# A change to a kernel

A Trainium2 kernel in raw Bass. Each change is traced through the code before it is run; then its result is given, and at the end why.

## The inputs

The reference program's inputs, by name, type and shape:

~~~text
x: float32 [32, 32, 512]
ctx_1024: float32 [32, 257, 512]
L0_xattn_Wq: float32 [512, 512]
L0_xattn_bq: float32 [512]
L0_xattn_Wk: float32 [512, 512]
L0_xattn_bk: float32 [512]
L0_xattn_Wv: float32 [512, 512]
L0_xattn_bv: float32 [512]
L0_xattn_Wo: float32 [512, 512]
L0_xattn_bo: float32 [512]
L0_xattn_raw_thresholds: float32 [16, 1, 1]
L0_attn_Wq: float32 [2, 8, 512, 64]
L0_attn_Wk: float32 [2, 8, 512, 64]
L0_attn_Wv: float32 [2, 8, 512, 64]
L0_attn_Wg: float32 [2, 512, 512]
L0_attn_Wo: float32 [2, 512, 512]
L0_attn_gn_scale: float32 [2, 512]
L0_attn_gn_bias: float32 [2, 512]
L0_attn_ln1_scale: float32 [2, 512]
L0_attn_ln1_bias: float32 [2, 512]
L0_attn_ln2_scale: float32 [2, 512]
L0_attn_ln2_bias: float32 [2, 512]
L0_attn_ffn_w1: float32 [2, 512, 2048]
L0_attn_ffn_w2: float32 [2, 2048, 512]
L0_ffn_router_w: float32 [8, 512]
L0_ffn_w_gate: float32 [8, 1024, 512]
L0_ffn_w_up: float32 [8, 1024, 512]
L0_ffn_w_down: float32 [8, 512, 1024]
~~~

## The kernel

This version passes the check below. Parts that the changes do not touch are left out, as marked.

~~~python
from contextlib import ExitStack
import numpy as np
import concourse.bass as bass
from concourse import mybir
F32 = mybir.dt.float32
F32R = mybir.dt.float32r
I32 = mybir.dt.int32
U32 = mybir.dt.uint32
ALU = mybir.AluOpType
ACT = mybir.ActivationFunctionType
AX = mybir.AxisListType
P = 128
D = 512
DC = D // P
NB, S = 32, 32
TOK = NB * S
NT = TOK // P
BPT = P // S
SK = 257
SKE = SK + 1
XH = 16
XD = D // XH
HPC = P // XD
L, H, E = 2, 8, 64
F = 2048
FC = F // P
# ... lines 27 to 32 stand in the diff
TAB_AT, WQ_AT, XN_AT = 53632, 71232, 169536
WS = 4
NE, HID = 8, 1024
GT = P
NG = (2 * TOK - NE) // GT + NE
PIECES = 6
TURN_AT = 6
NGE = NG + NG % 2
ROUTE = 3 * P + NE + NE * NE + NGE + NE * (TOK // GT) + 2 * NT + 1
NEG_HUGE = -3.0e38
INV_SQRT_XD = float(1.0 / np.sqrt(np.float32(XD)))
PARTS = [(0, 0), (0, 1), (1, 0)]
VEC = {"bq": 0, "bk": 4, "bv": 8, "thr": 12, "head": 16}
NVEC = 20
def r(ap):
    return ap.bitcast(F32)
def wait_alone(eng, semaphore, value):
    value = eng.compute_val(value)
# ... lines 51 to 53 left out
    for _ in range(n):
        nc.tensor.matmul(bk[:, 0:P], ident[:, :], ident[:, :], start=True, stop=True)
def products(nc, out, terms, lhs, rhs, start=True):
    steps = [(t, a, b) for t in terms for a, b in PARTS]
    for n, (t, a, b) in enumerate(steps):
        last = nc.tensor.matmul(out, lhs(t, a), rhs(t, b), start=start and n == 0, stop=n == len(steps) - 1)
    return last
class Ahead:
    def __init__(self, nc, at):
        def sb(name, shape, dt=F32):
            return nc.alloc_sbuf_tensor_at(name, shape, dt, offset=self.at[name])
# ... lines 65 to 67 left out
        self.wq, self.wk, self.wv = (sb(n, [P, 2, DC, D], F32R) for n in ("r_wq", "r_wk", "r_wv"))
# ... lines 69 to 90 left out
def build(nc, a, out, dbg=None):
    with ExitStack() as whole:
        def holder(stack):
            def sb(name, shape, dt=F32):
                return stack.enter_context(nc.sbuf_tensor(name, shape, dt))
            return sb
        taken = []
        def sem(name):
            taken.append(nc.alloc_semaphore(name))
            return taken[-1]
# ... lines 101 to 105 left out
        bank = [whole.enter_context(nc.psum_tensor(f"bank{i}", [P, 512], F32)) for i in range(8)]
        X_AT = -(-nc.sbuf_base // 32) * 32
        X = keep("X", [P, NT, D])
        ident = keep("ident", [P, P])
        vec = keep("vec", [P, NVEC])
# ... lines 111 to 117 left out
        if dbg != "x1":
            route = Route(nc, keep)
            experts = Experts()
            mixture(nc, a, out, whole, holder, sem, bank, X, A, ident, mhalf, route, experts, X_AT)
            retention_layers(nc, a, whole, holder, sem, bank, X, A, ident, vec, mhalf, x1_stats, route, ahead, experts)
            return
        if dbg == "x1":
            done = sem("dbg_done")
            with nc.Block() as block:
                @block.sync
                def _(sp):
# ... lines 129 to 131 left out
def cross_attention(nc, a, whole, holder, sem, bank, X, ident, vec, mhalf, x1_stats, ahead):
    def col(name, c=0):
        return vec[:, VEC[name] + c:VEC[name] + c + 1]
    with ExitStack() as phase:
        sb = holder(phase)
        wk = sb("wk", [P, 2, DC, D], F32R)
        wv = sb("wv", [P, 2, DC, D], F32R)
# ... lines 139 to 157 stand in the diff
        craw = sb("craw", [P, DC, NB])
        stats = sb("stats", [P, NT, 6])
# ... lines 160 to 163 left out
        with ExitStack() as inner:
            sbi = holder(inner)
            xT = sbi("xT", [P, 2, DC, TOK], F32R)
            wq = sbi("wq", [P, 2, DC, D], F32R)
        with ExitStack() as inner:
            sbi = holder(inner)
            v = [sbi(f"v{i}", [P, 2, D]) for i in range(2)]
            u = sbi("u", [P, DC, SKE])
            ex = sbi("ex", [P, DC, SKE])
# ... lines 173 to 181 stand in the diff
            sc = sbi("sc", [P, DC])
            nb = sbi("nb", [P, DC])
# ... lines 184 to 186 left out
            ctx_in = [sem("ctx_in0"), sem("ctx_in1")]
            ctx_hi, ctx_lo, zeroed = sem("ctx_hi"), sem("ctx_lo"), sem("zeroed")
            x_in = [sem(f"x_in{i}") for i in range(4)]
            vec_in, id_in, cl_in, misc_in = sem("vec_in"), sem("id_in"), sem("cl_in"), sem("misc_in")
            w_in = [sem(f"w_in{i}") for i in range(4)]
# ... lines 192 to 198 stand in the diff
            T_BANK = (0, 1, 5, 6)
            A, xn0 = ahead.A, ahead.xn0
            ahead_w = [(w, half) for w in (ahead.wq, ahead.wk, ahead.wv) for half in range(2)]
            names = "ag ve rs a0 st xh turned xf xn_hi xn_lo w_hi w_lo q_ps k_ps".split()
            e = {n: sem("a_" + n) for n in names}
# ... lines 204 to 215 stand in the diff
                def _(sp):
                    def load(it, k):
                        b = BPT * it + k
                        sp.dma_start(ctxraw[k % 2][:, :, :], ctx_view[bass.ds(b, 1), :, :].rearrange("o p (c n) -> p (o c) n", c=DC)).then_inc(ctx_in[k % 2], 16)
# ... lines 220 to 222 left out
                    sp.dma_start(ident[:, :], a["ident"]).then_inc(id_in, 16)
                    for i in range(2):
                        sp.dma_start(raw[i][:, :, :], weights[i][0]).then_inc(w_in[i], 16)
                        if i == 0:
                            sp.dma_start(vec[:, :], a["vec"]).then_inc(vec_in, 16)
# ... lines 228 to 231 left out
                    sp.dma_start(ctxraw[0][:, :, :], a["ctx"][0].rearrange("p (c n) -> p c n", c=DC)).then_inc(ctx_in[0], 16)
                    sp.wait_ge(w_hi, DC)
# ... lines 234 to 241 stand in the diff
                    load(0, 1)
                    for k in range(2, BPT):
# ... lines 244 to 246 left out
                    with sp.Fori(1, NT - 1) as it:
                        for k in range(BPT):
                            sp.wait_ge(ctx_hi, BPT * it + k - 1)
                            sp.wait_ge(ctx_lo, BPT * it + k - 1)
# ... lines 251 to 253 left out
                    for k in range(BPT):
                        sp.wait_ge(ctx_hi, BPT * (NT - 1) + k - 1)
                        sp.wait_ge(ctx_lo, BPT * (NT - 1) + k - 1)
# ... lines 257 to 271 left out
                def _(pool):
                    nc.gpsimd.memset(mhalf[:, :], -0.5).then_inc(half_set, 1)
                    for i in range(2):
                        nc.gpsimd.memset(r(ctx[i][:, :, :, SK:SKE]), 0.0).then_inc(zeroed, 1)
                    pool.wait_ge(half_set, 1)
                    for i in range(3):
                        pool.wait_ge(veps_ok, i + 1)
                        cols = slice(2 * i, 2 * i + 2) if i < 2 else slice(4, 8)
                        nc.gpsimd.tensor_tensor(rstd[:, cols], veps[:, cols], mhalf[:, 0:cols.stop - cols.start], ALU.pow).then_inc(rstd_ok, 1)
                    def context_lo(it, k, b):
# ... lines 282 to 309 stand in the diff
                                context_lo(it, k + 1, b + 1)
                            if k == 2:
                                add_bias(it)
                            if last and k == BPT - 1:
                                ahead_root(slice(0, NT - 1), 1)
                                ahead_root(slice(NT - 1, NT), 2)
                            normalise(b)
                    def add_bias(t):
                        pool.wait_ge(xh_ok, NT)
                        xt = X[:, bass.ds(t, 1), :].rearrange("p o d -> p (o d)")
                        nc.gpsimd.tensor_tensor(xt, xt, bo_bc[:, :], ALU.add).then_inc(x1_ok, 1)
                    def ahead_root(cols, n):
# ... lines 322 to 328 stand in the diff
                    body(NT - 1, False, True)
                @block.scalar
                def _(act):
# ... lines 332 to 334 left out
                    def query_weight_hi(dc):
                        act.wait_ge(w_in[0], 16)
                        cols = slice(dc * P, (dc + 1) * P)
# ... lines 338 to 340 left out
                        nc.scalar.activation(xT[:, 0, :, t * P:(t + 1) * P], bank[T_BANK[t % 4]][:, :].rearrange("p (c n) -> p c n", c=DC),
                                             ACT.Copy).then_inc(xT_hi, 1)
# ... lines 343 to 350 stand in the diff
                    turned_hi(1)
                    turned_hi(2)
# ... lines 353 to 358 left out
                    nc.scalar.activation(th[:, 3, :], th[:, 2, :], ACT.Ln, bias=1.0).then_inc(th_act, 1)
                    act.wait_ge(vl_ps, 1)
                    nc.scalar.activation(vlast[:, :, :], bank[4][:, 0:DC * NB].rearrange("p (c n) -> p c n", c=DC), ACT.Copy).then_inc(vl_ok, 1)
                    act.wait_ge(vec_in, 16)
# ... lines 363 to 375 left out
                    def context_hi(k, use, b):
                        act.wait_ge(ctx_in[k % 2], 16 * use)
                        nc.scalar.activation(ctx[k % 2][:, 0, :, 0:SK], ctxraw[k % 2][:, :, :], ACT.Copy).then_inc(ctx_hi, 1)
                    def exps(b):
                        act.wait_ge(soft_ok, 5 * b + 5)
                        for c in range(DC):
                            nc.scalar.activation(ex[:, c, 0:SK], u[:, c, 0:SK], ACT.Exp, bias=nb[:, c:c + 1], scale=sc[:, c:c + 1]).then_inc(ex_ok, 1)
                    def turned(b):
                        for kt in range(2):
                            act.wait_ge(p_turned, 2 * b + kt + 1)
                            nc.scalar.activation(pT[:, kt, :, :], bank[4 + kt][:, :].rearrange("p (c n) -> p c n", c=DC), ACT.Copy).then_inc(pT_ok, 1)
# ... lines 387 to 389 left out
                    def body(it, first, last):
                        for k in range(BPT):
                            b = BPT * it + k
                            begin = first and k == 0
                            if begin:
# ... lines 395 to 419 stand in the diff
                    ahead_hi(1)
# ... lines 421 to 427 stand in the diff
                    act.wait_ge(e["xf"], DC)
                    nc.scalar.activation(xn0[:, 0, :, :], xf, ACT.Copy).then_inc(e["xn_hi"], 1)
# ... lines 430 to 432 left out
                    act.wait_ge(v_ps, 2 * NB)
# ... lines 434 to 436 left out
                def _(dve):
                    def statistics_of(tiles):
# ... lines 439 to 445 left out
                        nc.vector.tensor_scalar(veps[:, tiles.start:tiles.stop], mv[:, tiles.start:tiles.stop, 1], 1e-5, None, ALU.add).then_inc(veps_ok, 1)
                    def normalise_x(t):
# ... lines 448 to 450 left out
                        nc.vector.tensor_scalar(xh[:, t % 2, :], X[:, t, :], mv[:, t, 0:1], rstd[:, t:t + 1],
                                                ALU.subtract, ALU.mult).then_inc(xh_ok, 1)
                    def turned_lo(t):
                        dve.wait_ge(xT_hi, t + 1)
                        nc.vector.tensor_tensor(xT[:, 1, :, t * P:(t + 1) * P], bank[T_BANK[t % 4]][:, :].rearrange("p (c n) -> p c n", c=DC),
                                                r(xT[:, 0, :, t * P:(t + 1) * P]), ALU.subtract).then_inc(xT_lo, 1)
                    def weight_lo(i):
                        dve.wait_ge(w_hi, DC + i)
                        nc.vector.tensor_tensor(weights[i][1][:, 1, :, :], raw[i % 3][:, :, :], r(weights[i][1][:, 0, :, :]), ALU.subtract).then_inc(w_lo, 1)
                    def query_weight_lo(dc):
# ... lines 461 to 472 stand in the diff
                    normalise_x(1)
                    normalise_x(2)
# ... lines 475 to 482 left out
                    dve.wait_ge(vec_in, 16)
                    raw_thr = vec[:, VEC["thr"]:VEC["thr"] + DC]
                    nc.vector.scalar_tensor_tensor(th[:, 0, :], raw_thr, -1.0, raw_thr, ALU.mult, ALU.max).then_inc(th_dve, 1)
                    nc.vector.tensor_scalar(th[:, 1, :], raw_thr, 0.0, None, ALU.max).then_inc(th_dve, 1)
                    query_weight_lo(3)
# ... lines 488 to 501 stand in the diff
                    nc.vector.tensor_tensor(th[:, 4, :], th[:, 1, :], th[:, 3, :], ALU.add).then_inc(th_dve, 1)
                    dve.wait_ge(th_dve, 3)
                    nc.vector.tensor_scalar(thr[:, :], th[:, 4, :], float(np.sqrt(np.float32(XD))), None, ALU.mult).then_inc(th_dve, 1)
                    def weigh(b):
                        for c in range(DC):
                            dve.wait_ge(ex_ok, DC * b + c + 1)
                            nc.vector.scalar_tensor_tensor(pr[:, c, 0:SK], u[:, c, 0:SK], floor[:, c:c + 1], ex[:, c, 0:SK],
                                                           ALU.is_gt, ALU.mult, accum_out=psums[:, c:c + 1]).then_inc(pr_ok, 1)
# ... lines 510 to 512 left out
                    def last_token(b):
                        dve.wait_ge(spread_ps, b + 1)
                        if not (isinstance(b, int) and b == 0):
# ... lines 516 to 526 stand in the diff
                        nc.vector.tensor_tensor(oT[:, :, k * S:(k + 1) * S], bank[7][:, 0:P].rearrange("p (c n) -> p c n", c=DC),
                                                olast[:, :, :], ALU.add).then_inc(oT_ok, 1)
                    def bias_heads(t):
                        dve.wait_ge(oT_ok, BPT * (t + 1))
                        nc.vector.tensor_tensor(oT[:, :, :], oT[:, :, :], vec[:, VEC["bv"]:VEC["bv"] + DC].unsqueeze(2).broadcast_to([P, DC, P]),
                                                ALU.add).then_inc(oT_biased, 1)
                    def softmax_terms(b):
                        n = 5 * b
                        dve.wait_ge(u_ok, DC * b + DC)
                        nc.vector.tensor_scalar(keepany[:, :], umax[:, :], 0.0, None, ALU.is_gt).then_inc(soft_ok, 1)
                        nc.vector.tensor_scalar(floor[:, :], umax[:, :], 0.0, NEG_HUGE, ALU.is_le, ALU.mult).then_inc(soft_ok, 1)
                        dve.wait_ge(soft_ok, n + 2)
                        nc.vector.tensor_scalar(sc[:, :], keepany[:, :], INV_SQRT_XD, None, ALU.mult).then_inc(soft_ok, 1)
                        dve.wait_ge(soft_ok, n + 3)
                        nc.vector.tensor_tensor(nb[:, :], sc[:, :], umax[:, :], ALU.mult).then_inc(soft_ok, 1)
                        dve.wait_ge(soft_ok, n + 4)
                        nc.vector.tensor_scalar(nb[:, :], nb[:, :], -1.0, None, ALU.mult).then_inc(soft_ok, 1)
                    def project_lo(t):
                        dve.wait_ge(oT_hi, t + 1)
                        nc.vector.tensor_tensor(oT_hl[:, 1, :, :], oT[:, :, :], r(oT_hl[:, 0, :, :]), ALU.subtract).then_inc(oT_lo, 1)
                    def add_x(t):
                        dve.wait_ge(x1_ok, t + 1)
                        dve.wait_ge(o_ps, t + 1)
                        xt = X[:, bass.ds(t, 1), :].rearrange("p o d -> p (o d)")
                        nc.vector.tensor_tensor(xt, bank[7][:, :], xt, ALU.add).then_inc(x1_sum, 1)
                    def statistics(t):
                        dve.wait_ge(x1_sum, t + 1)
                        nc.vector.bn_stats(x1_stats[:, bass.ds(t, 1), :].rearrange("p o s -> p (o s)"),
                                           X[:, bass.ds(t, 1), :].rearrange("p o d -> p (o d)")).then_inc(x1_measured, 1)
                    def ahead_rows(t):
                        nc.vector.tensor_scalar(A[:, t, :], X[:, t, :], a_mv[:, t, 0:1], a_rstd[:, t:t + 1], ALU.subtract, ALU.mult).then_inc(e["a0"], 1)
                    def ahead_lo(j):
                        dve.wait_ge(e["w_hi"], j + 1)
                        w, half = ahead_w[j]
                        cols = slice(half * 256, (half + 1) * 256)
                        nc.vector.tensor_tensor(w[:, 1, :, cols], ahead.wraw[j % WS][:, :, :], r(w[:, 0, :, cols]), ALU.subtract).then_inc(e["w_lo"], 1)
                    def body(it, first, last=False):
                        for k in range(BPT):
                            b = BPT * it + k
                            begin = first and k == 0
# ... lines 567 to 590 stand in the diff
                                last_token(b - 1)
# ... lines 592 to 608 stand in the diff
                    with dve.Fori(1, NT - 1) as it:
                        body(it, False)
# ... lines 611 to 616 stand in the diff
                    ahead_rows(1)
                    dve.wait_ge(e["xn_hi"], 1)
                    nc.vector.tensor_tensor(xn0[:, 1, :, :], xf, r(xn0[:, 0, :, :]), ALU.subtract).then_inc(e["xn_lo"], 1)
                    heads(BPT - 1, NB - 1)
                    bias_heads(NT - 1)
                    ahead_rows(2)
                    project_lo(NT - 1)
# ... lines 624 to 630 left out
                def _(pe):
                    pe.wait_ge(id_in, 16)
                    def turn_x(t):
# ... lines 634 to 637 left out
                        for c in range(DC):
                            last = nc.tensor.transpose(bank[T_BANK[t % 4]][:, c * P:(c + 1) * P], xh[:, t % 2, c * P:(c + 1) * P], ident[:, :])
                        last.then_inc(x_turned, 1)
# ... lines 641 to 647 stand in the diff
                                 lambda c, h: xT[:, h, c, half * 512:(half + 1) * 512]).then_inc(q_ps, 1)
                    for t in range(4):
# ... lines 650 to 652 left out
                    for dc in range(DC):
                        for c in range(DC):
                            last = nc.tensor.matmul(bank[4][:, dc * NB:(dc + 1) * NB], raw[1][:, c, dc * P:(dc + 1) * P], craw[:, c, :],
# ... lines 656 to 661 left out
                    pe.wait_ge(xT_lo, NT)
                    for n in range(4, 8):
# ... lines 664 to 678 stand in the diff
                        pe.wait_ge(v_ok, 2 * b + 2)
                        if t_sum is not None:
                            pe.wait_ge(x1_sum, t_sum)
                        for c in range(DC):
                            for kt in range(2):
# ... lines 684 to 702 stand in the diff
                        products(nc, bank[7][:, :], range(DC), lambda c, h: oT_hl[:, h, c, :], lambda c, h: wo[:, h, c, :]).then_inc(o_ps, 1)
                    def body(it, first):
                        for k in range(BPT):
                            b = BPT * it + k
                            begin = first and k == 0
                            pe.wait_ge(ctx_lo, b + 1)
                            for dc in range(DC):
                                if dc < 2 and not begin:
# ... lines 711 to 737 stand in the diff
                        last = nc.tensor.transpose(bank[2][:, c * P:(c + 1) * P], xh[:, 0, c * P:(c + 1) * P], ident[:, :])
                    last.then_inc(e["turned"], 1)
                    pe.wait_ge(oT_ok, NB - 1)
                    attend(BPT - 1, NB - 1, None)
                    pe.wait_ge(e["xn_lo"], 1)
                    pe.wait_ge(e["w_lo"], 2)
                    products(nc, bank[0][:, :], range(DC), lambda c, h: xn0[:, h, c, :], lambda c, h: ahead.wq[:, h, c, :]).then_inc(e["q_ps"], 1)
                    project(NT - 1)
                    pe.wait_ge(e["w_lo"], 4)
                    products(nc, bank[1][:, :], range(DC), lambda c, h: xn0[:, h, c, :], lambda c, h: ahead.wk[:, h, c, :]).then_inc(e["k_ps"], 1)
def retention_layers(nc, a, whole, holder, sem, bank, X, A, ident, vec, mhalf, x1_stats, route, ahead, experts):
    with ExitStack() as phase:
        sb = holder(phase)
# ... lines 751 to 769 left out
        wv = ahead.wv
# ... lines 771 to 779 left out
        kT = sba("r_kT", [P, DC, P])
        qT = sba("r_qT", [P, DC, P])
# ... lines 782 to 826 left out
        with nc.Block() as block:
            @block.sync
            def _(sp):
# ... lines 830 to 880 left out
            def _(pool):
# ... lines 882 to 931 left out
            def _(act):
# ... lines 933 to 938 left out
                for layer in range(L):
# ... lines 940 to 948 left out
                    def scale_columns(dst, name, bk, turned, value, done):
                        act.wait_ge(turned, value)
                        for c in range(DC):
                            nc.scalar.activation(dst[:, c, :], bk[:, c * P:(c + 1) * P], ACT.Identity, scale=lnv[:, name, 0, c:c + 1],
                                                 bias=lnv[:, name, 1, c:c + 1]).then_inc(done, 1)
# ... lines 954 to 965 left out
                    def norm2_hi(t):
                        n = n0 + t
                        z, bk = (1, bank[1]) if t < 4 else (t % 2, bank[2])
# ... lines 969 to 1056 left out
            def _(dve):
# ... lines 1058 to 1077 left out
                for layer in range(L):
# ... lines 1079 to 1088 left out
                    def rotate(n, j):
                        dve.wait_ge(m["q_ps" if j == 0 else "k_ps"], n + 1)
                        src = bank[j][:, :].rearrange("p (g e) -> p g e", e=E // 2)
# ... lines 1092 to 1094 left out
                    def heads(z):
                        return z.rearrange("p (h e) -> p h e", e=E)
# ... lines 1097 to 1308 left out
            def _(pe):
                for n in ("x_turned", "q_ps", "k_ps"):
                    pe.sem_inc(m[n], 1)
                for layer in range(L):
                    n0 = 8 * layer
                    def turn(src, bk):
                        for c in range(DC):
                            last = nc.tensor.transpose(bk[:, c * P:(c + 1) * P], src[:, c * P:(c + 1) * P], ident[:, :])
                        return last
# ... lines 1318 to 1488 left out
def mixture(nc, a, out, whole, holder, sem, bank, X, A, ident, mhalf, route, experts, X_AT):
    with ExitStack() as phase:
        sb = holder(phase)
# ... lines 1492 to 1495 left out
        with ExitStack() as inner:
            sbi = holder(inner)
            tab, rw = route.tab, route.rw
            upper, ones = tab[:, 0:P], tab[:, P:2 * P]
# ... lines 1500 to 1556 left out
            PIECE_AT = {G0: 0, U0: 1, G1: 2, U1: 3, D0: 4, D1: 5}
# ... lines 1558 to 1586 left out
            def sync(sp):
                for pos in (D0, D1):
                    sp.dma_start(raw[pos][:, :, :], a["we"][0, PIECE_AT[pos], :, :].rearrange("p (c n) -> p c n", c=DC)).then_inc(w_in[pos], 16)
                def load(g, pos, expert, changed):
                    first = fixed(g, 1) and pos in staged
                    sp.wait_ge(m["w_lo"], len(staged) if first else done(g - 1, pos))
                    src = a["we"][bass.ds(expert, 1), PIECE_AT[pos], :, :].rearrange("o p (c n) -> p (o c) n", c=DC)
# ... lines 1594 to 1607 left out
                rows = TOK // 4
# ... lines 1609 to 1808 left out
            def tensor(pe):
# ... lines 1810 to 1831 left out
                def turn(src, bk, semaphore):
                    for c in range(DC):
                        last = nc.tensor.transpose(bk[:, c * P:(c + 1) * P], src[:, c * P:(c + 1) * P], ident[:, :])
                    last.then_inc(semaphore, 1)
# ... lines 1836 to 1884 left out
def position_tables():
# ... lines 1886 to 1897 left out
    decay = d.reshape(DC, 2, P, P).transpose(2, 1, 0, 3)
    return np.tile(rot, (BPT, 1, 1)).astype(f), decay.astype(f)
def arrays_of(inputs):
    g = {k: np.asarray(v) for k, v in inputs.items()}
    out = {"x": g["x"].reshape(TOK, D)}
    ctx = g["ctx_1024"]
    cT = ctx.transpose(0, 2, 1).reshape(NB, DC, P, SK).transpose(0, 2, 1, 3)
    out["ctx"] = cT.reshape(NB, P, DC * SK)
    out["ctx_last"] = ctx[:, SK - 1, :].T.reshape(DC, P, NB).transpose(1, 0, 2)
    for n, k in (("xwq", "Wq"), ("xwk", "Wk"), ("xwv", "Wv"), ("xwo", "Wo")):
# ... lines 1908 to 1920 stand in the diff
    wa = np.concatenate([wq, wk, wv, g["L0_attn_Wg"], g["L0_attn_Wo"]], axis=2)
    out["wa"] = wa.reshape(L, DC, P, 10, 256).transpose(0, 3, 2, 1, 4).reshape(L, 10, P, DC * 256)
    w1 = g["L0_attn_ffn_w1"].reshape(L, DC, P, FC, P).transpose(0, 3, 2, 1, 4).reshape(L, FC, P, D)
    w2 = g["L0_attn_ffn_w2"].reshape(L, FC, P, D)
    out["wf"] = np.concatenate([w1, w2], axis=3)
    out["gn"] = np.broadcast_to(np.stack([g["L0_attn_gn_scale"], g["L0_attn_gn_bias"]], 1)[:, None], (L, P, 2, D))
# ... lines 1927 to 1938 left out
    col = lambda v: np.broadcast_to(v.astype(np.float32).reshape(-1), (P, v.size))
# ... lines 1940 to 1943 left out
    out["route_tab"] = np.concatenate([(i[:, None] < i[None, :]).astype(np.float32), np.ones((P, P), np.float32), col(i), col(e),
                                       col(e[None, :] < e[:, None]), col(np.arange(NGE)), col(steps), np.tile(ids, (1, 2)), TOK + i[:, None]],
                                      axis=1).astype(np.float32)
# ... lines 1947 to 1958 left out
~~~

## The check

Each version is built for the chip and then run in the instruction-level simulator with its race detector on. The run must end, and the outputs must be finite and agree with the reference within bounds. A version can fail by a data race, a semaphore race, a deadlock, NaN or inf, wrong values, a read of memory that it has not written, or a refusal by the build. The simulator fills memory that was never written with NaN and refuses most reads of bytes that still belong to an earlier tile.

## Change 1, to the kernel above

~~~diff
--- before.py
+++ after.py
@@ -27,6 +27,7 @@
 FS = 4
 PAIR = (slice(0, E), slice(E, 2 * E))
 K_BANK = (0, 1, 4, 5)
+S_BANK = (4, 5, 2, 3)
 LATE_AT = 4
 STAGE_AT = (3, 6, 9, 12)
 R_BANK = (2, 2, 2, 2, 2, 0, 1, 2)
@@ -139,19 +140,20 @@
         vlast = sb("vlast", [P, DC, NB])
         thr = sb("thr", [P, DC])
         bo_bc = sb("bo_bc", [P, D])
-        own_q = sb("own_q", [P, S])
-        same_head = sb("same_head", [P, P])
+        ones = sb("x_ones", [P, XD])
         lnv = sb("x_lnv", [P, 2, 2, DC])
         a_mv = sb("a_mv", [P, NT, 2])
         a_veps = sb("a_veps", [P, NT])
         a_rstd = sb("a_rstd", [P, NT])
         sb("up_to_wq", [P, (WQ_AT - nc.sbuf_base) // 4])
-        qT = sb("qT", [P, 2, DC, TOK], F32R)
+        qT = sb("qT", [P, DC, TOK])
+        sb("after_qT", [P, DC, TOK])
         raw = [None] + [sb(f"raw{i}", [P, DC, D]) for i in (1, 2)]
         ctx = [sb(f"ctx{i}", [P, 2, DC, SKE], F32R) for i in range(2)]
         ctxraw = [sb(f"ctxraw{i}", [P, DC, SK]) for i in range(2)]
         wo = sb("wo", [P, 2, DC, D], F32R)
-        qbd = sb("qbd", [P, 2, DC, P], F32R)
+        qb = sb("qb", [P, DC, S])
+        sb("after_qb", [P, DC, 2 * P - S])
         raw[0] = sb("raw0", [P, DC, D])
         xh = sb("xh", [P, 2, D])
         xf = xh[:, 1, :].rearrange("p (c n) -> p c n", c=DC)
@@ -173,9 +175,9 @@
             pr = sbi("pr", [P, DC, SKE])
             pT = sbi("pT", [P, 2, DC, P])
             oT = sbi("oT", [P, DC, P])
-            kT = sbi("kT", [P, 2, DC, SKE], F32R)
+            kT = sbi("kT", [P, DC, SK])
             oT_hl = sbi("oT_hl", [P, 2, DC, P], F32R)
-            plast = sbi("plast", [P, DC, S])
+            plast = sbi("plast", [P, HPC, XD])
             olast = sbi("olast", [P, DC, S])
             umax = sbi("umax", [P, DC])
             keepany = sbi("keepany", [P, DC])
@@ -192,7 +194,7 @@
             half_set, x_stats, x_aggr, veps_ok, rstd_ok = sem("half_set"), sem("x_stats"), sem("x_aggr"), sem("veps_ok"), sem("rstd_ok")
             xh_ok, x_turned, xT_hi, xT_lo = sem("xh_ok"), sem("x_turned"), sem("xT_hi"), sem("xT_lo")
             w_hi, w_lo = sem("w_hi"), sem("w_lo")
-            q_ps, q_hi, q_lo = sem("q_ps"), sem("q_hi"), sem("q_lo")
+            q_ps, q_ok = sem("q_ps"), sem("q_ok")
             vl_ps, vl_ok = sem("vl_ps"), sem("vl_ok")
             th_act, th_dve = sem("th_act"), sem("th_dve")
             weights = [(a["xwq"], wq), (a["xwv"], wv), (a["xwk"], wk), (a["xwo"], wo)]
@@ -204,12 +206,12 @@
             ahead_in = [sem(f"a_in{i}") for i in range(WS)]
             tables_in = sem("a_tables")
             k_ps, v_ps, s_ps, p_turned, pv_ps, o_ps = (sem(n) for n in ("k_ps", "v_ps", "s_ps", "p_turned", "pv_ps", "o_ps"))
-            k_hi, k_lo, v_ok = (sem(n) for n in ("k_hi", "k_lo", "v_ok"))
+            k_ok, v_ok = (sem(n) for n in ("k_ok", "v_ok"))
             u_ok, soft_ok, ex_ok, pr_ok, rsum_ok, pn_ok, plast_ok = (
                 sem(n) for n in ("u_ok", "soft_ok", "ex_ok", "pr_ok", "rsum_ok", "pn_ok", "plast_ok"))
             pT_ok, spread_ps, olast_ok, oT_ok, oT_biased, oT_hi, oT_lo, x1_sum, x1_ok = (
                 sem(n) for n in ("pT_ok", "spread_ps", "olast_ok", "oT_ok", "oT_biased", "oT_hi", "oT_lo", "x1_sum", "x1_ok"))
-            qbd_ok, x1_measured = sem("qbd_ok"), sem("x1_measured")
+            qb_ok, x1_measured = sem("qb_ok"), sem("x1_measured")
             ctx_view = a["ctx"]
             with nc.Block() as block:
                 @block.sync
@@ -234,8 +236,7 @@
                     sp.wait_ge(w_lo, DC)
                     sp.dma_start(raw[0][:, :, :], weights[3][0]).then_inc(w_in[3], 16)
                     sp.dma_start(bo_bc[:, :], a["bo_bc"]).then_inc(misc_in, 16)
-                    sp.dma_start(own_q[:, :], a["own_q"]).then_inc(misc_in, 16)
-                    sp.dma_start(same_head[:, :], a["same_head"]).then_inc(misc_in, 16)
+                    sp.dma_start(ones[:, :], a["x_ones"]).then_inc(misc_in, 16)
                     sp.dma_start(lnv[:, :, :, :], a["lnv"][bass.ds(0, 1), :, :].rearrange("o p n -> p (o n)")).then_inc(misc_in, 16)
                     def ahead_load(j):
                         sp.dma_start(ahead.wraw[j % WS][:, :, :], a["wa"][0, j, :, :].rearrange("p (c n) -> p c n", c=DC)).then_inc(ahead_in[j % WS], 16)
@@ -282,28 +283,24 @@
                         pool.wait_ge(ctx_hi, b + 1)
                         nc.gpsimd.tensor_tensor(ctx[k % 2][:, 1, :, 0:SK], ctxraw[k % 2][:, :, :], r(ctx[k % 2][:, 0, :, 0:SK]),
                                                 ALU.subtract).then_inc(ctx_lo, 1)
-                    def spread_q(b):
-                        src = r(qT[:, :, :, :]).rearrange("p h c n -> p (h c) n")[:, :, bass.ds(b * S, S)]
-                        nc.gpsimd.tensor_tensor(qbd[:, :, :, :].rearrange("p h c (g n) -> p (h c) g n", g=HPC),
-                                                src.unsqueeze(2).broadcast_to([P, 2 * DC, HPC, S]),
-                                                vec[:, VEC["head"]:VEC["head"] + HPC].unsqueeze(1).unsqueeze(3).broadcast_to([P, 2 * DC, HPC, S]),
-                                                ALU.mult).then_inc(qbd_ok, 1)
+                    def own_queries(b):
+                        nc.gpsimd.tensor_tensor(qb[:, :, :], qT[:, :, bass.ds(b * S, S)], ones[:, :].unsqueeze(1).broadcast_to([P, DC, S]),
+                                                ALU.mult).then_inc(qb_ok, 1)
                     def normalise(b):
                         pool.wait_ge(rsum_ok, b + 1)
                         nc.gpsimd.tensor_tensor(pr[:, :, 0:SK], pr[:, :, 0:SK], rsum[:, :].unsqueeze(2).broadcast_to([P, DC, SK]),
                                                 ALU.mult).then_inc(pn_ok, 1)
                         pool.wait_ge(pn_ok, b + 1)
-                        nc.gpsimd.tensor_tensor(plast[:, :, :], pr[:, :, SK - 1:SK].broadcast_to([P, DC, S]),
-                                                own_q[:, :].unsqueeze(1).broadcast_to([P, DC, S]), ALU.mult).then_inc(plast_ok, 1)
+                        nc.gpsimd.tensor_tensor(plast[:, :, :], pr[:, :, SK - 1:SK].broadcast_to([P, HPC, XD]),
+                                                ones[:, :].unsqueeze(1).broadcast_to([P, HPC, XD]), ALU.mult).then_inc(plast_ok, 1)
                     def body(it, first, last):
                         for k in range(BPT):
                             b = BPT * it + k
                             if not (first and k == 0):
-                                pool.wait_ge(s_ps, DC * b)
+                                pool.wait_ge(s_ps, b)
                             else:
-                                pool.wait_ge(vec_in, 16)
-                                pool.wait_ge(q_lo, 2 * DC)
-                            spread_q(b)
+                                pool.wait_ge(q_ok, 2 * DC)
+                            own_queries(b)
                             if not (last and k == BPT - 1):
                                 if not (first and k == 0):
                                     pool.wait_ge(v_ps, 2 * b)
@@ -322,7 +319,7 @@
                         pool.wait_ge(e["ve"], n)
                         nc.gpsimd.tensor_tensor(a_rstd[:, cols], a_veps[:, cols], mhalf[:, 0:cols.stop - cols.start], ALU.pow).then_inc(e["rs"], 1)
                     context_lo(0, 0, 0)
-                    pool.wait_ge(misc_in, 64)
+                    pool.wait_ge(misc_in, 48)
                     body(0, True, False)
                     with pool.Fori(1, NT - 1) as it:
                         body(it, False, False)
@@ -343,8 +340,8 @@
                     def query_hi(n):
                         half, dc = n // 4, n % 4
                         act.wait_ge(q_ps, n + 1)
-                        nc.scalar.activation(qT[:, 0, dc, half * 512:(half + 1) * 512], bank[2 + n % 2][:, :], ACT.Identity,
-                                             bias=col("bq", dc)).then_inc(q_hi, 1)
+                        nc.scalar.activation(qT[:, dc, half * 512:(half + 1) * 512], bank[2 + n % 2][:, :], ACT.Identity,
+                                             bias=col("bq", dc)).then_inc(q_ok, 1)
                     query_weight_hi(0)
                     turned_hi(0)
                     query_weight_hi(1)
@@ -395,25 +392,29 @@
                                 act.wait_ge(zeroed, 2)
                             for dc in range(DC):
                                 act.wait_ge(k_ps, DC * b + dc + 1)
-                                nc.scalar.activation(kT[:, 0, dc, :], bank[K_BANK[dc]][:, 0:SKE], ACT.Identity, bias=col("bk", dc)).then_inc(k_hi, 1)
-                                if dc == 1 and k == 1 and not first:
+                                nc.scalar.activation(kT[:, dc, :], bank[K_BANK[dc]][:, 0:SK], ACT.Identity, bias=col("bk", dc)).then_inc(k_ok, 1)
+                                if dc == 3 and k == 1 and not first:
                                     heads_hi(it - 1)
                                 if dc == 1 and not (last and k == BPT - 1):
                                     context_hi(k + 1, 2 * it + (k + 1) // 2 + 1, b + 1)
                             act.wait_ge(v_ps, 2 * b + 1)
                             nc.scalar.activation(v[k % 2][:, 0, :], bank[0][:, :], ACT.Copy).then_inc(v_ok, 1)
-                            if not begin:
-                                turned(b - 1)
                             act.wait_ge(v_ps, 2 * b + 2)
                             nc.scalar.activation(v[k % 2][:, 1, :], bank[1][:, :], ACT.Copy).then_inc(v_ok, 1)
-                            exps(b)
+                            if last and k == BPT - 1:
+                                exps(b)
+                                turned(b - 1)
+                            else:
+                                if not begin:
+                                    turned(b - 1)
+                                exps(b)
                     body(0, True, False)
                     with act.Fori(1, NT - 1) as it:
                         body(it, False, False)
                     body(NT - 1, False, True)
                     def ahead_hi(j):
                         act.wait_ge(ahead_in[j % WS], 16 * (j // WS) + 16)
-                        act.wait_ge(qbd_ok, NB)
+                        act.wait_ge(qb_ok, NB)
                         w, half = ahead_w[j]
                         nc.scalar.activation(w[:, 0, :, half * 256:(half + 1) * 256], ahead.wraw[j % WS][:, :, :], ACT.Copy).then_inc(e["w_hi"], 1)
                     ahead_hi(0)
@@ -421,7 +422,7 @@
                     turned(NB - 1)
                     act.wait_ge(e["turned"], 1)
                     act.wait_ge(w_lo, DC + 3)
-                    act.wait_ge(misc_in, 64)
+                    act.wait_ge(misc_in, 48)
                     for c in range(DC):
                         nc.scalar.activation(xf[:, c, :], bank[2][:, c * P:(c + 1) * P], ACT.Identity, scale=lnv[:, 0, 0, c:c + 1],
                                              bias=lnv[:, 0, 1, c:c + 1]).then_inc(e["xf"], 1)
@@ -461,12 +462,6 @@
                         dve.wait_ge(w_hi, dc + 1)
                         cols = slice(dc * P, (dc + 1) * P)
                         nc.vector.tensor_tensor(wq[:, 1, :, cols], raw[0][:, :, cols], r(wq[:, 0, :, cols]), ALU.subtract).then_inc(w_lo, 1)
-                    def query_lo(n):
-                        half, dc = n // 4, n % 4
-                        dve.wait_ge(q_hi, n + 1)
-                        hi = qT[:, 0, dc, half * 512:(half + 1) * 512]
-                        nc.vector.scalar_tensor_tensor(qT[:, 1, dc, half * 512:(half + 1) * 512], bank[2 + n % 2][:, :], col("bq", dc),
-                                                       r(hi), ALU.add, ALU.subtract).then_inc(q_lo, 1)
                     statistics_of(range(0, 2))
                     statistics_of(range(2, 4))
                     normalise_x(0)
@@ -488,14 +483,9 @@
                     statistics_of(range(4, 8))
                     for n in range(4):
                         normalise_x(4 + n)
-                        query_lo(n)
                         turned_lo(4 + n)
                     weight_lo(1)
-                    query_lo(4)
-                    query_lo(5)
                     weight_lo(2)
-                    query_lo(6)
-                    query_lo(7)
                     weight_lo(3)
                     dve.wait_ge(th_act, 2)
                     dve.wait_ge(th_dve, 2)
@@ -516,11 +506,11 @@
                             dve.wait_ge(oT_ok, b)
                         nc.vector.tensor_tensor(olast[:, :, :], bank[6][:, 0:P].rearrange("p (c n) -> p c n", c=DC),
                                                 vlast[:, :, bass.ds(b, 1)].broadcast_to([P, DC, S]), ALU.mult).then_inc(olast_ok, 1)
-                    def threshold(b, cs):
-                        for c in cs:
-                            dve.wait_ge(s_ps, DC * b + c + 1)
-                            nc.vector.tensor_scalar(u[:, c, 0:SK], bank[2 + c % 2][:, 0:SK], thr[:, c:c + 1], None,
-                                                    ALU.subtract, ALU.max, accum_out=umax[:, c:c + 1]).then_inc(u_ok, 1)
+                    def threshold(b):
+                        dve.wait_ge(s_ps, b + 1)
+                        for g in range(HPC):
+                            nc.vector.tensor_scalar(u[:, g, 0:SK], bank[S_BANK[g]][:, 0:SK], thr[:, g:g + 1], None,
+                                                    ALU.subtract, ALU.max, accum_out=umax[:, g:g + 1]).then_inc(u_ok, 1)
                     def heads(k, b):
                         dve.wait_ge(pv_ps, b + 1)
                         dve.wait_ge(olast_ok, b + 1)
@@ -567,24 +557,24 @@
                             if k == BPT - 1 and not first:
                                 statistics(it - 1)
                             final = last and k == BPT - 1
-                            for dc in range(DC):
-                                dve.wait_ge(k_hi, DC * b + dc + 1)
-                                nc.vector.scalar_tensor_tensor(kT[:, 1, dc, :], bank[K_BANK[dc]][:, 0:SKE], col("bk", dc), r(kT[:, 0, dc, :]),
-                                                               ALU.add, ALU.subtract).then_inc(k_lo, 1)
-                                if dc == 1 and k == 1 and not first:
-                                    project_lo(it - 1)
+                            if k == 2 and not first:
+                                add_x(it - 1)
+                            if not (first and k < 2):
+                                heads((k - 2) % BPT, b - 2)
                             if k == 1 and not first:
-                                add_x(it - 1)
+                                bias_heads(it - 1)
+                                project_lo(it - 1)
                             if final:
                                 dve.wait_ge(x1_measured, NT - 1)
                                 for t in range(NT - 1):
                                     nc.vector.bn_aggr(a_mv[:, t, :], x1_stats[:, t, :]).then_inc(e["ag"], 1)
                                 dve.wait_ge(e["ag"], NT - 1)
                                 nc.vector.tensor_scalar(a_veps[:, 0:NT - 1], a_mv[:, 0:NT - 1, 1], 1e-5, None, ALU.add).then_inc(e["ve"], 1)
+                            threshold(b)
+                            softmax_terms(b)
+                            if final:
                                 dve.wait_ge(e["rs"], 1)
                                 ahead_rows(0)
-                            threshold(b, (0, 1))
-                            if final:
                                 dve.wait_ge(e["a0"], 1)
                                 nc.vector.bn_stats(stats[:, 0, :], A[:, 0, :]).then_inc(e["st"], 1)
                             if not begin:
@@ -592,17 +582,10 @@
                             if final:
                                 dve.wait_ge(e["st"], 1)
                                 nc.vector.bn_aggr(a_mv[:, NT - 1, :], stats[:, 0, :]).then_inc(e["ag"], 1)
-                            threshold(b, (2, 3))
-                            if final:
                                 dve.wait_ge(e["ag"], NT)
                                 nc.vector.tensor_scalar(a_veps[:, NT - 1:NT], a_mv[:, NT - 1, 1:2], 1e-6, None, ALU.add).then_inc(e["ve"], 1)
-                            softmax_terms(b)
                             weigh(b)
                             reciprocal(b)
-                            if not begin:
-                                heads((k - 1) % BPT, b - 1)
-                            if k == 0 and not first:
-                                bias_heads(it - 1)
                     dve.wait_ge(th_dve, 4)
                     dve.wait_ge(vl_ok, 1)
                     body(0, True)
@@ -611,6 +594,7 @@
                     body(NT - 1, False, True)
                     dve.wait_ge(e["rs"], 2)
                     nc.vector.tensor_scalar(xh[:, 0, :], A[:, 0, :], a_mv[:, NT - 1, 0:1], a_rstd[:, NT - 1:NT], ALU.subtract, ALU.mult).then_inc(e["xh"], 1)
+                    heads(BPT - 2, NB - 2)
                     ahead_lo(0)
                     ahead_lo(1)
                     last_token(NB - 1)
@@ -641,7 +625,7 @@
                     def query(n):
                         half, dc = n // 4, n % 4
                         if n >= 2:
-                            pe.wait_ge(q_lo, n - 1)
+                            pe.wait_ge(q_ok, n - 1)
                         if n < DC:
                             pe.wait_ge(w_lo, n + 1)
                         products(nc, bank[2 + n % 2][:, :], range(DC), lambda c, h: wq[:, h, c, dc * P:(dc + 1) * P],
@@ -664,15 +648,19 @@
                         query(n)
                     pe.wait_ge(vl_ok, 1)
                     pe.wait_ge(w_lo, DC + 2)
-                    pe.wait_ge(misc_in, 64)
-                    def turn(b):
+                    pe.wait_ge(misc_in, 48)
+                    def turn(b, ahead_of_end=True):
                         pe.wait_ge(pn_ok, b + 1)
+                        if ahead_of_end:
+                            pe.wait_ge(u_ok, DC * b + DC + 2)
                         for kt in range(2):
                             for c in range(DC):
                                 last = nc.tensor.transpose(bank[4 + kt][:, c * P:(c + 1) * P], pr[:, c, kt * P:(kt + 1) * P], ident[:, :])
                             last.then_inc(p_turned, 1)
                         pe.wait_ge(plast_ok, b + 1)
-                        nc.tensor.matmul(bank[6][:, 0:P], same_head[:, :], plast[:, :, :].rearrange("p c n -> p (c n)"),
+                        if not (isinstance(b, int) and b == 0):
+                            pe.wait_ge(olast_ok, b)
+                        nc.tensor.matmul(bank[6][:, 0:P], plast[:, :, :].rearrange("p g n -> p (g n)"), ident[:, :],
                                          start=True, stop=True).then_inc(spread_ps, 1)
                     def attend(k, b, t_sum):
                         pe.wait_ge(pT_ok, 2 * b + 2)
@@ -684,19 +672,18 @@
                                 for g in range(HPC):
                                     rows = slice(g * XD, (g + 1) * XD)
                                     last = nc.tensor.matmul(bank[7][rows, c * S:(c + 1) * S], v[k % 2][:, kt, c * P + g * XD:c * P + (g + 1) * XD],
-                                                            pT[:, kt, c, g * S:(g + 1) * S], start=kt == 0, stop=kt == 1)
+                                                            pT[:, kt, g, c * S:(c + 1) * S], start=kt == 0, stop=kt == 1)
                         last.then_inc(pv_ps, 1)
-                    def score(b, cs, begin):
-                        for c in cs:
-                            pe.wait_ge(k_lo, DC * b + c + 1)
-                            if not (begin and c < 2):
-                                pe.wait_ge(u_ok, DC * b + c - 1)
-                            if c == 0:
-                                pe.wait_ge(qbd_ok, b + 1)
-                                if begin:
-                                    pe.wait_ge(q_lo, 2 * DC)
-                            products(nc, bank[2 + c % 2][:, 0:SKE], range(1), lambda _, h: qbd[:, h, c, :],
-                                     lambda _, h: kT[:, h, c, :]).then_inc(s_ps, 1)
+                    def score(b, begin):
+                        pe.wait_ge(k_ok, DC * b + DC)
+                        pe.wait_ge(qb_ok, b + 1)
+                        if not begin:
+                            pe.wait_ge(u_ok, DC * b)
+                        for g in range(HPC):
+                            rows = slice(g * XD, (g + 1) * XD)
+                            for c in range(DC):
+                                last = nc.tensor.matmul(bank[S_BANK[g]][c * S:(c + 1) * S, 0:SK], qb[rows, c, :], kT[rows, c, :], start=True, stop=True)
+                        last.then_inc(s_ps, 1)
                     def project(t):
                         pe.wait_ge(oT_lo, t + 1)
                         pe.wait_ge(w_lo, DC + 3)
@@ -711,27 +698,27 @@
                                     pe.wait_ge(v_ok, 2 * b - 1 + dc)
                                 products(nc, bank[K_BANK[dc]][:, 0:SKE], range(DC), lambda c, h: wk[:, h, c, dc * P:(dc + 1) * P],
                                          lambda c, h: ctx[k % 2][:, h, c, :]).then_inc(k_ps, 1)
+                                if dc == 1 and not (first and k < 2):
+                                    if not (first and k == 2):
+                                        pe.wait_ge(oT_ok, b - 2)
+                                    attend((k - 2) % BPT, b - 2, it if k == 2 and not first else None)
                             def value(kt):
-                                pe.wait_ge(k_lo, DC * b + 1 + kt)
+                                pe.wait_ge(k_ok, DC * b + 1 + kt)
                                 products(nc, bank[kt][:, :], range(DC), lambda c, h: ctx[k % 2][:, h, c, kt * P:(kt + 1) * P],
                                          lambda c, h: wv[:, h, c, :]).then_inc(v_ps, 1)
                             value(0)
+                            score(b, begin)
+                            value(1)
                             if k == 1 and not first:
                                 project(it - 1)
                             if not begin:
-                                pe.wait_ge(k_lo, DC * b + DC)
                                 turn(b - 1)
-                            score(b, (0, 1), begin)
-                            value(1)
-                            score(b, (2, 3), begin)
-                            if not begin:
-                                if not (first and k == 1):
-                                    pe.wait_ge(oT_ok, b - 1)
-                                attend(k - 1, b - 1, it if k == 1 and not first else None)
                     body(0, True)
                     with pe.Fori(1, NT) as it:
                         body(it, False)
-                    turn(NB - 1)
+                    pe.wait_ge(oT_ok, NB - 2)
+                    attend(BPT - 2, NB - 2, None)
+                    turn(NB - 1, False)
                     pe.wait_ge(e["xh"], 1)
                     pe.wait_ge(u_ok, DC * NB)
                     for c in range(DC):
@@ -1908,13 +1895,12 @@
         out[n] = chunked(g["L0_xattn_" + k].T)
     thr = g["L0_xattn_raw_thresholds"].reshape(XH)
     vecs = [by_partition(g["L0_xattn_" + k]) for k in ("bq", "bk", "bv")]
-    vecs.append(np.repeat(thr.reshape(DC, HPC), XD, axis=1).T)
+    vecs.append(np.repeat(thr.reshape(DC, HPC).T, S, axis=1).T)
     vecs.append(np.repeat(np.eye(HPC, dtype=np.float32), XD, axis=0))
     out["vec"] = np.concatenate(vecs, axis=1)
     out["bo_bc"] = np.broadcast_to(g["L0_xattn_bo"], (P, D))
     out["ident"] = np.eye(P, dtype=np.float32)
-    out["own_q"] = np.tile(np.eye(S, dtype=np.float32), (HPC, 1))
-    out["same_head"] = np.kron(np.eye(HPC, dtype=np.float32), np.ones((XD, XD), np.float32))
+    out["x_ones"] = np.ones((P, XD), np.float32)
     split = lambda w: w.transpose(0, 2, 1, 3).reshape(L, D, H, E // 2, 2).transpose(0, 1, 2, 4, 3).reshape(L, D, D)
     wq, wk = split(g["L0_attn_Wq"]), split(g["L0_attn_Wk"])
     wv = g["L0_attn_Wv"].transpose(0, 2, 1, 3).reshape(L, D, D)
~~~

### Trace

1. Hunks in order.
- Constants: `S_BANK = (4, 5, 2, 3)` is new.
- SBUF: `ones` replaces `own_q` and `same_head`; `qT` becomes one fp32 plane plus filler; `qb` replaces `qbd` plus filler.
- Inner SBUF: `kT` is `[P, DC, SK]` in one plane; `plast` is `[P, HPC, XD]`.
- Semaphores: `q_ok`, `k_ok`, `qb_ok` replace the hi/lo sets.
- sync: one table load fewer, and `misc_in` reaches 48.
- Pool: `own_queries`, the new `plast`, and `s_ps` waits in units of one per block.
- Scalar: a single write of `qT` and of `kT`; `heads_hi` moves to dc 3; the order of `turned`/`exps` changes in the last block.
- Vector: `query_lo` and the low half of k are removed; `threshold(b)` reads four banks after one `s_ps`; `heads` runs two blocks late; `add_x` moves to k = 2.
- Tensor: `turn` has waits on `u_ok` and `olast_ok`; `score` is 16 row/column tiles; `attend` runs two blocks late, between k chunks 1 and 2.
- Host: `thr` layout and `x_ones`.

2. SBUF shapes. `qT` plus `after_qT` is 2·DC·TOK words, as before. `qb` plus `after_qb` is DC·S + DC·(2P−S) = 2·DC·P words, the old `qbd`. `ones` is 32 words against 160 before, and the gap goes into `up_to_wq`, which pads to a fixed address. `plast` keeps 128 words and `kT` shrinks. Nothing grows.

3. Are the score matmuls legal? `qb[rows, c, :]` and `kT[rows, c, :]` both start at partition 32g, with output at partitions 32c of `bank[S_BANK[g]]`. Each row tile g has its own bank. The Trainium skill's tensor-engine tiling text says row and column tiles compose, and its PSUM page forbids only different row tiles in one bank at once. N = 257 fp32 fits a bank. Each output is one matmul with `start=True`, so clearing bits in its quadrant harms no open group.

4. Index meaning. Score partition c·32+n in column g is head 4c+g. `thr.reshape(DC, HPC).T` repeated 32 times, then transposed, gives `thr[c·32+n, g]`, which matches. `turn` transposes `pr[:, g, ...]`, so `pT[:, kt, g, c*S:(c+1)*S]` is head (c, g), which `attend` now takes. The spread product with lhsT `plast[(c,n),(g,j)]` and identity gives out[(g,j),(c,n)] = pr[(c,n),g], the layout `olast` needs. Values agree.

5. Counters. `misc_in`: `bo_bc`, `ones`, `lnv` make 48, and all three waiters use 48. `q_ok` ends at 8, matching `2 * DC`. `s_ps` is b+1 after block b; the pool waits for `b` before overwriting `qb`, so score(b−1) has finished. `k_ok` reaches 4b+4, and `score` waits for that.

6. Can blocks wait on each other? Take b = 6 (it 1, k 2).
- PE does k chunks 0 and 1, then `attend(2, 4, 1)`, which waits for `oT_ok` 4 and `x1_sum` 1.
- Vector does `add_x(0)` first, needing `o_ps` 1 from b = 5, then `heads(0, 4)` from that attend, then threshold(6).
- PE's `turn(5)` needs `u_ok` 4·5+4+2 = 26, which is threshold(6) g = 0 and 1, after score(6), already issued.
- Scalar's `turned(5)` then runs, followed by `exps(6)`.
- At k = 1, `heads_hi(it - 1)` sits after chunk 3 and needs `bias_heads`, which follows `heads(b-2)`, which follows PE's attend at chunk 1. No cycle.
- The tail: `attend(NB-2)` waits for `oT_ok` 30, and `heads(BPT - 2, NB - 2)` then consumes it.

7. Reuse of `v`, `pT`, `pr`, `plast`. `attend(b-2)` reads `v[k%2]` before `value(0)` of block b on the same in-order matmul stream, and scalar rewrites it only after that `v_ps`. `turned(b-1)` follows `p_turned`, issued after `attend(b-2)`. `weigh(b)` rewrites `pr` after `last_token(b-1)` has seen `spread_ps` b, which comes after the transposes. The same wait covers `plast` through `rsum_ok`. Bank 6 has the new `olast_ok` wait.

8. Banks 4 and 5 now carry three things: k chunks 2 and 3, scores g = 0 and 1, and the transposes. Score after k chunk: `pe.wait_ge(k_ok, DC * b + DC)` covers scalar's read. Transposes after scores: `u_ok` 4b+2 in `turn(b-1)` covers vector's read of both banks. Question: what holds k chunk 2 of block b, writing bank 4, until scores of block b−1 have been read out of it?

9. Middle trip, b = 6. In block 5, PE executed `turn(4)`, waiting for `u_ok` 4·4+4+2 = 22: threshold(5) g = 0 and 1 are done. `attend(4)` in block 6 then waits for `pT_ok` 10, so the transposes of `turn(4)` have been copied out. Bank 4 is free. The general case rests on `turn` having run in the previous block.

10. First trips. Block 0 has `begin` true: PE issues k chunks 0–3, `value(0)`, `score(0)` into banks 4, 5, 2, 3, then `value(1)`. `if not begin: turn(b - 1)` is skipped, so no `u_ok` wait occurs. Block 1: `pe.wait_ge(ctx_lo, 2)`; chunk 0 waits for `v_ok` 1, chunk 1 for `v_ok` 2. The attend is guarded by `not (first and k < 2)`, so it is skipped at k = 1. Chunk 2 then writes `bank[K_BANK[2]]`, bank 4, and chunk 3 bank 5, with no wait of their own: the only one is `if dc < 2 and not begin`.

11. Does one of those waits carry threshold(0) indirectly?
- `v_ok` 2: scalar in block 0 emits both `v_ok` after `v_ps` 1 and 2, before `exps(0)`, the first place it waits for `soft_ok`. No link to vector's threshold.
- `ctx_lo` 2: pool runs `own_queries(0)`, then `context_lo(0, 1, 1)`, which waits for `ctx_hi` 2 only; `normalise(0)`, which waits for vector, comes afterwards.
- `ctx_hi` 2: scalar emits it after k chunk 1 of block 0.

None follows `u_ok` 1 or 2. Vector's `threshold(0)` reads `bank[4]` and `bank[5]` after `s_ps` 1 alone, and vector must also finish `weight_lo(3)` and the `th_dve` chain first, while PE waits only for `w_lo` DC+2. So vector may still be behind when PE writes.

12. This is a TensorE write against a VectorE read of one bank in the same quadrants, with nothing ordering them. The PSUM page of the Trainium skill says such accesses need a semaphore by bank and quadrant, and that hardware does not arbitrate. The first `u_ok` wait on PE that could help is `pe.wait_ge(u_ok, DC * b)` in `score(1)`, issued after chunks 2 and 3.

13. Banks 2 and 3: `score(b)` waits for `u_ok` 4b, and the first use follows `q_ok` 8 through `qb_ok`. No second fault there.

14. Weighing: the index work, counters and steady-state order hold; the one gap is block 1, where k chunks 2 and 3 overwrite banks 4 and 5 unordered with `threshold(0)`. It is there on every schedule as a missing order, and comes before any wrong value could reach an output. The forecast is a data race on bank 4.

Verdict before the run: it fails with a data race (chance of passing: 6 in 100).

### Result

The version failed with a data race.

~~~text
PsumBankConflict: PSUM bank conflict (core 0): PE WRITE(bank4) and the earlier DVE READ(bank4) both use PSUM bank 4, partitions 0-31, and nothing orders them: the earlier instruction is DVE instruction #47 and engine PE is only synchronized with DVE instructions through #43.
Prior Instruction I-946 : DVE TensorScalarPtr wait:S[s_ps]>=1 out=[dt.float32@u_set:[[1032, 128], [1, 257]], dt.float32@umax_set:[[4, 128], [1, 1]]] in=[dt.float32@bank4_set:[[512, 128], [1, 257]], dt.float32@thr_set:[[4, 128], [1, 1]]] op0=AluOpType.subtract reverse0=False op1=AluOpType.max reverse1=False apply_transpose=False is_tensor_scalar_addr=False is_scalar_tensor_tensor=False is_tensor_tensor_scan=False negate_second_output=False  update:S[u_ok]++1
Current Instruction I-1788 :  PE Matmult out=[dt.float32@bank4_set:[[512, 128], [1, 258]]] in=[dt.float32r@ctx1_set:[[2064, 128], [1, 258]], dt.float32r@wk_set+256:[[4096, 128], [1, 128]]] start_tensor_calc=True stop_tensor_calc=False tile_size=(128, 128) tile_position=(0, 0) 
~~~

## Trying a fix

Steps 10 and 11 found this fault. `I-946` is the `g = 0` read in `threshold(0)`. `I-1788`, reading `ctx1_set`, is k chunk 2 of block 1 writing bank 4 without a `u_ok` wait. Chunk 3 repeats it on bank 5. Later blocks are covered by `turn`.

~~~diff
--- before.py
+++ after.py
@@ -697,4 +697,6 @@
                                 if dc < 2 and not begin:
                                     pe.wait_ge(v_ok, 2 * b - 1 + dc)
+                                if first and k == 1 and dc >= 2:
+                                    pe.wait_ge(u_ok, dc - 1)
                                 products(nc, bank[K_BANK[dc]][:, 0:SKE], range(DC), lambda c, h: wk[:, h, c, dc * P:(dc + 1) * P],
                                          lambda c, h: ctx[k % 2][:, h, c, :]).then_inc(k_ps, 1)
~~~

`u_ok` 1 and 2 complete the bank 4 and bank 5 reads of `threshold(0)` before chunks 2 and 3 write. `score(0)` is already issued, and vector needs nothing from block 1 for those reads, so no cycle arises. From block 2, `turn(b - 2)` has waited for `u_ok` 4b - 2. No memory is added. The remaining risk is a later fault among the moved waits or the left-out lines that this race hid. Chance of passing: 82 in 100.

The patched version passed the check.

The patched version passed the check; it was not run on a chip. The run bears out the cause and both parts of the forecast: no cycle arose and no later fault appeared. The patch cures the fault: chunk 2 waits for the bank 4 read alone, chunk 3 for the bank 5 read as well. It gives up only the unsafe overlap of those writes with `threshold(0)` in block 1.

## Why change 1 failed

The deciding rule is the one on the PSUM page of the Trainium skill: order engines by bank and quadrant. In the passing kernel the scores lay in `bank[2 + c % 2]`, while in the block loop bank 4 held only k chunks, guarded by `k_lo`, and transposes, guarded by `pT_ok`. A chip does not arbitrate; a late vector engine would collide or read k values as scores (not run).

The trace in hindsight. The trace's forecast was right: a data race on bank 4. Steps 10 to 12 decided it, and they hold.

Step 6 is false in "`attend(2, 4, 1)`": with k = 2 and b = 6 the call `attend((k - 2) % BPT, b - 2, ...)` is `attend(0, 4, 1)`. The waits it lists, `oT_ok` 4 and `x1_sum` 1, are right, and the slot parity is unchanged.

Step 7's "through `rsum_ok`" rests on a left-out line, the increment in `reciprocal`. The passing run of the patched version supports steps 3 to 9, apart from that call, in the simulator only. It showed no second fault.

To carry over. When a PSUM bank gains a new reader, list every next writer of that bank and check the first loop trips separately. An order that rests on a wait elsewhere in the loop is absent wherever a first-trip guard skips that wait, unless another wait or an explicit drain gives it.
